# A change to a kernel

A Trainium2 kernel in raw Bass. Each change is traced through the code before it is run; then its result is given, and at the end why.

## The inputs

The reference program's inputs, by name, type and shape:

~~~text
L0_attn_hidden_states: float32 [8, 256, 256]
L0_attn_Wi: float32 [256, 256]
L0_attn_Wf: float32 [256, 256]
L0_attn_Wg: float32 [256, 256]
L0_attn_g_norm_weight: float32 [256]
L0_attn_Wo: float32 [256, 256]
L0_ffn_gate_w: float32 [8, 256]
L0_ffn_router_bias: float32 [8]
L0_ffn_W1: float32 [8, 256, 176]
L0_ffn_W3: float32 [8, 256, 176]
L0_ffn_W2: float32 [8, 176, 256]
L0_ffn_sw1: float32 [352, 256]
L0_ffn_sw3: float32 [352, 256]
L0_ffn_sw2: float32 [256, 352]
L1_attn_Wq: float32 [256, 256]
L1_attn_bq: float32 [256]
L1_attn_Wk: float32 [256, 256]
L1_attn_bk: float32 [256]
L1_attn_Wv: float32 [256, 256]
L1_attn_bv: float32 [256]
L1_attn_Wo: float32 [256, 256]
L1_attn_bo: float32 [256]
L1_ffn_gate_w: float32 [256, 16]
L1_ffn_expert_bias: float32 [16]
L1_ffn_shared_gate_w: float32 [256, 128]
L1_ffn_shared_up_w: float32 [256, 128]
L1_ffn_shared_down_w: float32 [128, 256]
L1_ffn_experts_gate_up: float32 [16, 256, 256]
L1_ffn_experts_down: float32 [16, 128, 256]
~~~

## The kernel

This version passes the check below. Parts that the changes do not touch are left out, as marked.

~~~python
import numpy as np
import concourse.bass as bass
from concourse import mybir
from contextlib import ExitStack
F32 = mybir.dt.float32
F16 = mybir.dt.float16
I32 = mybir.dt.int32
ALU = mybir.AluOpType
ACT = mybir.ActivationFunctionType
AX = mybir.AxisListType
P = 128
D = 256
KD = D // P
# ... lines 14 to 16 left out
T = B * S
NTT = T // P
GT = 4
NG = NTT // GT
GW = GT * P
# ... lines 22 to 24 left out
SCORE_SCALE = 0.5
# ... lines 26 to 35 left out
def macaron_kernel(nc, a, out):
    ctx = ExitStack()
    with ctx:
# ... lines 39 to 42 left out
        X = sb("X", [P, NTT, D])
        XT = sb("XT", [P, KD, T])
        XN = sb("XN", [P, NTT, D])
        ident = sb("ident", [P, P])
        ones = sb("ones", [P, P])
# ... lines 48 to 52 left out
        epsc = sb("epsc", [P, 1])
        w13_at = sb("w13", [P, KD * MOE1.E * 2 * MOE1.H])
        w2_at = sb("w2", [P, MOE1.E * D])
        LAYERS = {}
        for n, m in (("f0", MOE0), ("f1", MOE1)):
            w2 = w2_at[:, :].rearrange("p (k e d) -> p k e d", k=len(m.KH), e=m.E)
            LAYERS[n] = dict(
                m=m,
                router=sb(n + "_router", [P, KD, m.E]),
                bias=sb(n + "_bias", [P, m.E]),
                w13=w13_at[:, 0:KD * m.E * 2 * m.H].rearrange("p (k e h) -> p k e h", k=KD, e=m.E),
                w2=[w2[0:kp, k] for k, kp in enumerate(m.KH)],
                s1=sb(n + "_s1", [P, KD, m.SH]),
                s3=sb(n + "_s3", [P, KD, m.SH]),
                s2=sb(n + "_s2", [P, len(m.KS), D]),
            )
        hw = {n: sb("h_" + n, [P, KD, D]) for n in ("wf", "wi", "wg", "wo")}
        hnorm = sb("h_norm", [P, KD])
        aw = {n: sb("a_" + n, [P, KD, D]) for n in ("wq", "wk", "wv", "wo")}
        abq = sb("a_bq", [P, KD])
        abk = sb("a_bk", [P, KD])
        abv = sb("a_bv", [P, D])
        abo = sb("a_bo", [P, D])
# ... lines 76 to 79 left out
        zeros = sb("zeros", [P, D])
# ... lines 81 to 103 left out
        lgT = c(GW)
# ... lines 105 to 123 left out
        f_lo16 = [c(NTT, P, dt=F16) for _ in range(2)]
        f_hi16 = [c(NTT, 48, dt=F16) for _ in range(2)]
        f_tok16 = [c(NTT, 48, dt=F16) for _ in range(2)]
        f_ge = c(48, MAXE, parts=1)
        marks_end, c.at = c.at, shared_at
        xs = [c(D) for _ in range(R)]
        xsT = [c(KD, P) for _ in range(2)]
        sg = [c(176) for _ in range(2)]
        hh = [c(176) for _ in range(2)]
        hT = [c(2, P) for _ in range(2)]
        ys = [c(D) for _ in range(R)]
# ... lines 135 to 137 left out
        f_empty = c(48)
        f_second = c(48)
        f_rows = c(48, dt=I32)
        f_eidf = c(48, parts=1)
        f_eid = c(48, dt=I32, parts=1)
        f_sg = [c(GW) for _ in range(2)]
        f_HT = [c(3, GW) for _ in range(3)]
        c = Carve()
        g_keep = [c(GW) for _ in range(KD)]
        g_in = [c(GW) for _ in range(KD)]
        g_si = [c(GW) for _ in range(KD)]
        g_t1 = [c(GW) for _ in range(KD)]
        g_o = [c(GW) for _ in range(KD)]
# ... lines 151 to 159 stand in the diff
        vz = c(2, BT, KD * 2 * P)
        pm = [c(2, S) for _ in range(2)]
        pT = [c(2, S) for _ in range(2)]
        fT = c(2, KD, S)
        xTb = c(2, KD, S)
        mx = [c(2) for _ in range(2)]
        nm = [c(2) for _ in range(2)]
        sm = [c(2) for _ in range(2)]
        ri = [c(2) for _ in range(2)]
        bank = [ctx.enter_context(nc.psum_tensor(f"bank{i}", [P, 512], F32)) for i in range(8)]
        x_rows = nc.dram_tensor("slot_rows", (MOE1.TILES * P, D), F32, kind="Internal").ap()
        y_rows = {n: nc.dram_tensor(n + "_result_rows", (2 * T + L["m"].TILES * P, D), F32, kind="Internal").ap()
                  for n, L in LAYERS.items()}
        x_in = [sem(f"x_in{g}") for g in range(NG)]
        loads = {}
        order = [("const", [(ident, a["ident"]), (ones, a["ones"]), (ones16, a["ones16"]),
                            (before16, a["before16"]), (iota, a["iota"]),
                            (tokens16, a["tokens16"]), (spare, a["spare"])])]
        for n in ("f0", "h", "f1", "a"):
            if n in LAYERS:
                L = LAYERS[n]
                order.append((n + "_router", [(L["router"], a[n + "_router"]), (L["bias"], a[n + "_bias"])]))
# ... lines 182 to 184 left out
                for k, kp in enumerate(L["m"].KH):
# ... lines 186 to 188 left out
            elif n == "h":
                order.append(("h", [(hw[k], a["h_" + k]) for k in hw] + [(hnorm, a["h_norm"])]))
# ... lines 191 to 195 left out
        def load_now(eng, name):
            for dst, src in dict(order)[name]:
                full = dst[tuple(slice(None) for _ in dst.shape)]
                eng.dma_start(full, src).then_inc(loads[name][0], 16)
        def loaded(eng, name):
            eng.wait_ge(*loads[name])
# ... lines 202 to 218 left out
        def stage(number, kind, prev):
            totals = dict(stats=NTT, aggr=NG, stdev=NG, rstd=NG, xn=NTT, xT_psum=NTT, xT=NTT)
            mixes = kind in LAYERS
            lists = {}
            if mixes:
                m = LAYERS[kind]["m"]
                nk, tiles = len(m.KS), m.TILES
                totals |= dict(weighted1=NTT, combined1=NTT, slotted=1, rows_out=16 * 2 * NTT, rl_psum=NG, rl_copied=NG, lg_psum=NG, scored=1,
                               route=ROUTE_STEPS, both=1, pos_psum=1, marks=2, map_psum=1, rows=1, experts=1,
                               up=NG * nk, silu=NG * nk, hid=NG * nk, down=NTT, shared_added=NTT)
                totals |= {k: tiles for k in ("r_xT_psum", "r_xT", "r_up", "r_silu", "r_hid", "r_hT_psum",
                                              "r_hT", "r_down", "r_y")}
                lists = dict(row_in=(R, 16 * tiles // R), y_out=(R, 16 * tiles // R), y_in=(NG, 16 * (1 + KD)))
# ... lines 232 to 238 stand in the diff
                totals |= {k: B * HEADS for k in ("s_psum", "mx", "nm", "ri", "pT_psum", "pT")}
            got = {k: count(k, n) for k, n in totals.items()}
            got |= {k: [count(f"{k}{q}", n) for q in range(copies)] for k, (copies, n) in lists.items()}
            got |= dict(kind=kind, prev=prev, mixes=mixes, before_attention=False, x_new=count(f"x_new{number % 2}", NTT))
            return got
        stages, prev = [], None
        for number, kind in enumerate(["f0", "h", "f0", "f1", "a", "f1"]):
            if prev is not None:
                prev["before_attention"] = kind == "a"
            prev = stage(number, kind, prev)
            stages.append(prev)
        out_stored = sem("out_stored")
        def known(j):
            return isinstance(j, int)
        def after(j, n):
            return not known(j) or j >= n
# ... lines 255 to 274 left out
        def back(b, h, n):
            return (b, h - n) if h >= n else (b - 1, h - n + HEADS)
        block = ctx.enter_context(nc.Block())
        @block.sync
        def _(sp):
            x_dram = a["x"].rearrange("(g t p) d -> g p t d", g=NG, p=P)
            def load_x(g):
                sp.dma_start(X[:, g * GT:(g + 1) * GT, :], x_dram[g]).then_inc(x_in[g], 16)
# ... lines 283 to 292 left out
            sp.dma_start(x_rows.rearrange("(n p) d -> p n d", p=P),
                         zeros[:, :].unsqueeze(1).broadcast_to((P, MOE1.TILES, D))).then_inc(rows_set, 16)
# ... lines 295 to 298 left out
            for n, s in enumerate(stages):
# ... lines 300 to 304 left out
                def load_rows(j, q, r):
                    if after(j, R):
                        sp.wait_ge(*s["r_xT_psum"](j - R + 1))
                    sp.dma_start(xs[q], x_rows[bass.ds(j * P, P), :]).then_inc(s["row_in"][q].sem, 16)
# ... lines 309 to 314 left out
                for g in range(NG):
                    sp.dma_start(XN[:, g * GT:(g + 1) * GT, :], first[g]).then_inc(s["y_in"][g].sem, 16)
                    for k in range(KD):
                        sp.dma_start(XT[:, k, g * GW:(g + 1) * GW].rearrange("p (t d) -> p t d", t=GT),
# ... lines 319 to 323 left out
            for g in range(NG):
                sp.wait_ge(*last["x_new"](GT * (g + 1)))
                sp.dma_start(out_t[g], X[:, g * GT:(g + 1) * GT, :]).then_inc(out_stored, 16)
            sp.wait_ge(out_stored, 16 * NG)
        @block.gpsimd
        def _(pool):
            pool.memset(epsc[:, :], EPS).then_inc(eps_set, 1)
            pool.memset(zeros[:, :], 0.0).then_inc(zeros_set, 1)
            pool.wait_ge(rows_set, 16)
            def scatter(dst, idx, src, done):
                pool.indirect_dma_start(out=dst, out_offset=bass.IndirectOffsetOnAxis(ap=idx, axis=0),
                                        in_=src, in_offset=None).then_inc(done.sem, 16)
            def copy_sequence(s, b):
# ... lines 337 to 339 left out
                pool.tensor_copy(xTb[:, b % 2], XT[:, :, b * S:(b + 1) * S]).then_inc(s["xTb"].sem, 1)
            for n, s in enumerate(stages):
# ... lines 342 to 356 left out
                for i in range(NTT):
# ... lines 358 to 366 left out
                    pool.tensor_tensor(X[:, i, :], XN[:, i, :], X[:, i, :], ALU.add).then_inc(s["combined1"].sem, 1)
        @block.scalar
        def _(act):
            act.wait_ge(eps_set, 1)
            def weight(s, g):
                if s is None or not s["mixes"]:
                    return
                act.wait_ge(*s["y_in"][g](16 * (1 + KD)))
                for i in range(GT * g, GT * (g + 1)):
                    act.activation(XN[:, i, :], XN[:, i, :], ACT.Copy,
                                   scale=wts[:, 0, i:i + 1]).then_inc(s["weighted1"].sem, 1)
            def stdev(s, g):
                act.wait_ge(*s["aggr"](g + 1))
                act.activation(sd[:, bass.ds(g * GT, GT)], mv[:, bass.ds(g * GT, GT), 1], ACT.Sqrt,
                               bias=epsc[:, :]).then_inc(s["stdev"].sem, 1)
            def copy_xT(s, g, t, banks=2):
                act.wait_ge(*s["xT_psum"](GT * g + t + 1))
                act.activation(XT[:, :, bass.ds((GT * g + t) * P, P)],
                               bank[t % banks][:, 0:D].rearrange("p (k n) -> p k n", k=KD),
                               ACT.Copy).then_inc(s["xT"].sem, 1)
            def mixture(s):
# ... lines 388 to 390 left out
                def logits(g):
                    act.wait_ge(*s["rl_psum"](g + 1))
                    act.activation(lgT[0:m.E, :], bank[6][0:m.E, :], ACT.Copy).then_inc(s["rl_copied"].sem, 1)
# ... lines 394 to 402 left out
                stdev(s, 0)
                stdev(s, 1)
                for g in range(NG):
                    for t in range(GT):
                        copy_xT(s, g, t)
                    if g + 2 < NG:
                        stdev(s, g + 2)
                    logits(g)
                act.wait_ge(*s["lg_psum"](NG))
                act.activation(f_score[:, 0:NTT * m.E], bank[7][:, 0:NTT * m.E], ACT.Sigmoid).then_inc(s["scored"].sem, 1)
                shared_silu(0, NG * nk)
                def xT(j, q, r):
                    act.wait_ge(*s["r_xT_psum"](j + 1))
                    if after(j, 2):
                        act.wait_ge(*s["r_up"](j - 1))
                    act.activation(xsT[q % 2], bank[q % 2][:, 0:D].rearrange("p (k n) -> p k n", k=KD),
                                   ACT.Copy).then_inc(s["r_xT"].sem, 1)
                def silu(j, q, r):
                    act.wait_ge(*s["r_up"](j + 1))
                    if after(j, 2):
                        act.wait_ge(*s["r_hid"](j - 1))
                    act.activation(sg[q % 2][:, 0:m.H], bank[2 + q % 2][:, 0:m.H], ACT.Silu).then_inc(s["r_silu"].sem, 1)
                def y(j, q, r):
                    act.wait_ge(*s["r_down"](j + 1))
                    if after(j, R):
                        act.wait_ge(*s["y_out"][q](16 * r))
                    act.activation(ys[q], bank[6 + q % 2][:, 0:D], ACT.Copy).then_inc(s["r_y"].sem, 1)
                def step(j, q, r):
                    if not known(j) or j < m.TILES:
                        silu(j, q, r)
                    if not known(j) or j + 2 < m.TILES:
                        xT(j + 2, (q + 2) % R, None)
                    if after(j, 2):
                        y(j - 2, (q - 2) % R, r if q >= 2 else r - 1)
                xT(0, 0, 0)
                xT(1, 1, 0)
                rounds(act, m.TILES, step, more=2)
            def recurrence(s):
# ... lines 441 to 484 stand in the diff
                        copy_xT(s, g, t, banks=1)
                def queries(b, side):
                    act.wait_ge(*s["q_psum"](b + 1))
                    for h in range(HEADS):
                        c, p = h // 2, h % 2
                        r = slice(p * HD, (p + 1) * HD)
                        act.activation(qz[r, side, h, :], bank[1][r, c * S:(c + 1) * S], ACT.Identity,
                                       bias=abq[r, c:c + 1]).then_inc(s["q"].sem, 1)
                def keys(b, side):
                    act.wait_ge(*s["k_psum"](b + 1))
                    for c in range(KD):
                        act.activation(kT[:, side, c, :], bank[1][:, c * S:(c + 1) * S], ACT.Identity,
                                       bias=abk[:, c:c + 1]).then_inc(s["k"].sem, 1)
                def exps(b, h):
                    n = HEADS * b + h
                    act.wait_ge(*s["nm"](n + 1))
                    if after(b, 1) or h >= 2:
                        act.wait_ge(*s["pT_psum"](n - 1))
                    for q in range(BT):
                        act.activation(pm[h % 2][:, q, :], bank[2 + h % 2][:, q * S:(q + 1) * S], ACT.Exp,
                                       scale=SCORE_SCALE, bias=nm[h % 2][:, q:q + 1],
                                       accum_out=sm[h % 2][:, q:q + 1]).then_inc(s["exp"].sem, 1)
                def copy_pT(b, h):
                    n = HEADS * b + h
                    act.wait_ge(*s["pT_psum"](n + 1))
                    if after(b, 1) or h >= 2:
                        act.wait_ge(*s["f_psum"](n - 1))
                    act.activation(pT[h % 2], bank[4 + h % 2][:, :].rearrange("p (k n) -> p k n", k=2),
                                   ACT.Copy).then_inc(s["pT"].sem, 1)
                def features(b, h, side):
                    act.wait_ge(*s["f_psum"](HEADS * b + h + 1))
                    act.activation(fT[:, side, h // 2, :], bank[6][:, (h // 2) * S:(h // 2 + 1) * S],
                                   ACT.Copy).then_inc(s["fT"].sem, 1)
                def step(b, side):
                    for h in range(HEADS):
# ... lines 520 to 525 left out
                        pb, ph = back(b, h, 2)
                        if after(b, 1) or h >= 2:
                            if not known(b) or pb < B:
                                copy_pT(pb, ph)
                        pb, ph = back(b, h, 3)
                        if (after(b, 1) or h >= 3) and ph % 2 and (not known(b) or pb < B):
                            features(pb, ph, side if h >= 3 else 1 - side)
                        if known(b) and (b, h) == (0, 0):
                            stdev(s, 3)
                        if known(b) and b < 2:
                            copy_xT(s, 2 + b, h, banks=1)
                for g in range(NG):
                    weight(s["prev"], g)
                stdev(s, 0)
                stdev(s, 1)
# ... lines 541 to 544 left out
                stdev(s, 2)
# ... lines 546 to 558 left out
        def _(pe):
            loaded(pe, "const")
            def transpose_x(s, g, t, banks=2):
                i = GT * g + t
                pe.wait_ge(*s["xn"](i + 1))
                if i >= banks:
                    pe.wait_ge(*s["xT"](i - banks + 1))
                for k in range(KD):
                    last = pe.transpose(bank[t % banks][:, k * P:(k + 1) * P], XN[:, i, k * P:(k + 1) * P], ident[:, :])
                last.then_inc(s["xT_psum"].sem, 1)
            def mixture(s):
# ... lines 570 to 578 left out
                def logits(g):
                    pe.wait_ge(*s["xT"](GT * (g + 1)))
                    for k in range(KD):
                        last = pe.matmul(bank[6][0:E, :], L["router"][:, k, :], XT[:, k, g * GW:(g + 1) * GW],
                                         start=(k == 0), stop=(k == KD - 1))
                    last.then_inc(s["rl_psum"].sem, 1)
                def shared_up(first, end):
                    for n in range(first, end):
# ... lines 587 to 590 left out
                        for w, b in ((L["s1"], 2), (L["s3"], 4)):
                            for k in range(KD):
                                last = pe.matmul(bank[b + n % 2][0:kp, :], w[:, k, c * P:c * P + kp],
                                                 XT[:, k, g * GW:(g + 1) * GW], start=(k == 0), stop=(k == KD - 1))
                        last.then_inc(s["up"].sem, 1)
                def shared_down(g):
                    pe.wait_ge(*s["hid"](nk * (g + 1)))
                    for t in range(GT):
# ... lines 599 to 601 left out
                        for c, kp in enumerate(m.KS):
                            last = pe.matmul(bank[6 + i % 2][:, 0:D], f_HT[g % 3][0:kp, c, t * P:(t + 1) * P],
# ... lines 604 to 623 left out
                loaded(pe, s["kind"] + "_router")
# ... lines 625 to 631 left out
                loaded(pe, s["kind"] + "_shared")
# ... lines 633 to 641 left out
                def xT(j, q, r):
                    pe.wait_ge(*s["row_in"][q](16 * (r + 1)))
                    if after(j, 2):
# ... lines 645 to 649 left out
                def experts(j, n):
                    back = 2 if after(j, 2) else 0
                    _, held["e"] = nc.values_load_multi_w_load_instructions(
                        f_eid[0:1, bass.ds(j - back, n + back)], engines=(mybir.EngineType.PE,), min_val=0, max_val=E - 1,
                        skip_runtime_bounds_check_because="the vector engine has limited them to the experts")
                    held["first"] = j if known(j) else R - 2
                    held["back"] = back
                def expert(j, q, ago):
                    at = j - held["first"] if known(j) else (q + ago - held["first"]) % R - ago
                    return held["e"][at + held["back"]]
                def up(j, q, r):
                    e = expert(j, q, 0)
                    pe.wait_ge(*s["r_xT"](j + 1))
                    if after(j, 2):
                        pe.wait_ge(*s["r_hid"](j - 1))
                    for k in range(KD):
                        last = pe.matmul(bank[2 + q % 2][:, 0:2 * m.H], xsT[q % 2][:, k, :],
                                         L["w13"][:, k, bass.ds(e, 1), :], start=(k == 0), stop=(k == KD - 1))
                    last.then_inc(s["r_up"].sem, 1)
                def hid(j, q, r):
                    pe.wait_ge(*s["r_hid"](j + 1))
                    if after(j, 2):
                        pe.wait_ge(*s["r_hT"](j - 1))
                    for k, kp in enumerate(m.KH):
# ... lines 674 to 676 left out
                def down(j, q, r):
                    e = expert(j, q, 2)
                    pe.wait_ge(*s["r_hT"](j + 1))
                    if after(j, 2):
                        pe.wait_ge(*s["r_y"](j - 1))
                    for k, kp in enumerate(m.KH):
                        last = pe.matmul(bank[6 + q % 2][:, 0:D], hT[q % 2][0:kp, k, :],
                                         L["w2"][k][:, bass.ds(e, 1), :], start=(k == 0), stop=(k == len(m.KH) - 1))
                    last.then_inc(s["r_down"].sem, 1)
                def step(j, q, r):
                    if not known(j) or j < m.TILES:
                        up(j, q, r)
                    if not known(j) or j + 2 < m.TILES:
                        xT(j + 2, (q + 2) % R, r if q < R - 2 else r + 1)
                    if after(j, 1) and (not known(j) or j - 1 < m.TILES):
                        hid(j - 1, (q - 1) % R, None)
                    if after(j, 2):
                        down(j - 2, (q - 2) % R, None)
                loaded(pe, s["kind"] + "_experts")
                pe.wait_ge(*s["experts"](1))
                xT(0, 0, 0)
                xT(1, 1, 0)
# ... lines 699 to 750 stand in the diff
                def transpose_group(g):
                    for t in range(GT):
                        transpose_x(s, g, t, banks=1)
                def project(b, w, psum):
                    for c in range(KD):
                        for k in range(KD):
                            last = pe.matmul(bank[1][:, c * S:(c + 1) * S], aw[w][:, k, c * P:(c + 1) * P],
                                             XT[:, k, bass.ds(b * S, S)], start=(k == 0), stop=(k == KD - 1))
                    last.then_inc(psum.sem, 1)
                def queries(b):
                    pe.wait_ge(*s["xT"](BT * (b + 1)))
                    if after(b, 1):
                        pe.wait_ge(*s["k"](KD * b))
                    project(b, "wq", s["q_psum"])
                def keys(b):
                    pe.wait_ge(*s["q"](HEADS * (b + 1)))
                    project(b, "wk", s["k_psum"])
                def values(b, side):
                    pe.wait_ge(*s["xTb"](b + 1))
                    if after(b, 3):
                        pe.wait_ge(*s["x_new"](BT * (b - 2)))
                    for t in range(BT):
                        for k in range(KD):
                            last = pe.matmul(bank[7][:, t * D:(t + 1) * D], xTb[:, side, k, t * P:(t + 1) * P],
                                             aw["wv"][:, k, :], start=(k == 0), stop=(k == KD - 1))
                    last.then_inc(s["v_psum"].sem, 1)
                def scores(b, h, side):
# ... lines 778 to 780 left out
                    if after(b, 1) or h >= 2:
# ... lines 782 to 786 left out
                def transpose_weights(b, h):
                    n = HEADS * b + h
                    pe.wait_ge(*s["pm"](BT * (n + 1)))
                    if after(b, 1) or h >= 2:
# ... lines 791 to 796 left out
                def features(b, h, side):
# ... lines 798 to 801 left out
                    if h % 2 == 0 and (after(b, 1) or h):
# ... lines 803 to 807 left out
                    last.then_inc(s["f_psum"].sem, 1)
                def project_out(b, side):
# ... lines 810 to 812 left out
                    for t in range(BT):
                        for c in range(KD):
                            last = pe.matmul(bank[7][:, t * D:(t + 1) * D], fT[:, side, c, t * P:(t + 1) * P],
                                             aw["wo"][:, c, :], start=(c == 0), stop=(c == KD - 1))
                    last.then_inc(s["o_psum"].sem, 1)
                def step(b, side):
                    for h in range(HEADS):
# ... lines 820 to 829 left out
                        pb, ph = back(b, h, 2)
                        if (after(b, 1) or h >= 2) and (not known(b) or pb < B):
                            transpose_weights(pb, ph)
                        pb, ph = back(b, h, 3)
                        if (after(b, 1) or h >= 3) and (not known(b) or pb < B):
                            features(pb, ph, side if h >= 3 else 1 - side)
                        if h == 3 and after(b, 1):
                            project_out(b - 1, 1 - side)
                        if known(b) and b < 2:
                            transpose_x(s, 2 + b, h, banks=1)
# ... lines 840 to 854 left out
        def _(dve):
            def x_tile(g, t):
                return X[:, bass.ds(GT * g + t, 1), :].rearrange("p a d -> p (a d)")
            def combine(s, g):
                dve.wait_ge(*s["y_in"][g](16 * (1 + KD)))
                for i in range(GT * g, GT * (g + 1)):
                    dve.wait_ge(*s["combined1"](i + 1))
                    x = X[:, i, :].rearrange("p (k d) -> p k d", k=KD)
                    dve.scalar_tensor_tensor(x, XT[:, :, i * P:(i + 1) * P], wts[:, 1, i:i + 1], x,
                                             ALU.mult, ALU.add).then_inc(s["x_new"].sem, 1)
            def moments(s, g):
                if s["prev"] is None:
                    dve.wait_ge(x_in[g], 16)
                else:
                    if s["prev"]["mixes"]:
                        combine(s["prev"], g)
                    dve.wait_ge(*s["prev"]["x_new"](GT * (g + 1)))
                for i in range(GT * g, GT * (g + 1)):
                    dve.bn_stats(st[:, i, :], X[:, i, :]).then_inc(s["stats"].sem, 1)
                for i in range(GT * g, GT * (g + 1)):
                    dve.wait_ge(*s["stats"](i + 1))
                    last = dve.bn_aggr(mv[:, i, :], st[:, i, :])
                last.then_inc(s["aggr"].sem, 1)
            def normalise(s, g):
                span = slice(GT * g, GT * (g + 1))
                dve.wait_ge(*s["stdev"](g + 1))
                dve.reciprocal(rs[:, span], sd[:, span]).then_inc(s["rstd"].sem, 1)
                dve.wait_ge(*s["rstd"](g + 1))
                for i in range(GT * g, GT * (g + 1)):
                    dve.tensor_scalar(XN[:, i, :], X[:, i, :], mv[:, i, 0:1], rs[:, i:i + 1],
                                      ALU.subtract, ALU.mult).then_inc(s["xn"].sem, 1)
            def norm(s, g):
                moments(s, g)
                normalise(s, g)
            def mixture(s):
# ... lines 890 to 893 left out
                def chain(ins):
                    steps[0] += 1
                    ins.then_inc(s["route"].sem, 1)
# ... lines 897 to 904 left out
                def choices():
                    dve.wait_ge(*s["scored"](1))
                    loaded(dve, s["kind"] + "_router")
                    chain(dve.tensor_tensor(sel, score, L["bias"][:, :].unsqueeze(1).broadcast_to((P, NTT, E)), ALU.add))
                    number = numbers.unsqueeze(1).broadcast_to((P, NTT, E))
                    for k in range(2):
# ... lines 911 to 917 left out
                        if k == 0:
                            chain(dve.scalar_tensor_tensor(sel, oh[0], -BIG, sel, ALU.mult, ALU.add))
                    chain(dve.memset(f_m16[:, NTT * E:(NTT + 1) * E], 0.0))
                    dve.tensor_tensor(f_m16[:, 0:NTT * E].rearrange("p (t e) -> p t e", e=E), oh[0], oh[1],
                                      ALU.add).then_inc(s["both"].sem, 1)
                def weights():
                    for k in range(2):
                        chain(dve.tensor_tensor(tmp, oh[k], score, ALU.mult))
                        chain(dve.tensor_reduce(f_top[:, k, :], tmp, AX.X, ALU.add))
                    chain(dve.tensor_tensor(f_sum, f_top[:, 0, :], f_top[:, 1, :], ALU.add))
                    if s["kind"] == "f0":
                        chain(dve.tensor_scalar(f_sum, f_sum, 1e-12, None, ALU.max))
                    else:
                        chain(dve.tensor_scalar(f_sum, f_sum, 1e-20, None, ALU.add))
                    chain(dve.reciprocal(f_sum, f_sum))
                    for k in range(2):
                        chain(dve.scalar_tensor_tensor(wts[:, k, :], f_top[:, k, :], 0.5, f_sum, ALU.mult, ALU.mult))
                def places():
# ... lines 936 to 939 left out
                    chain(dve.tensor_scalar(f_cnt[:, 0:E], total, float(P - 1), None, ALU.add))
                    chain(dve.tensor_scalar(tiles_i, f_cnt[:, 0:E], 7, None, ALU.arith_shift_right))
                    chain(dve.tensor_copy(tiles_f, tiles_i))
                    chain(dve.tensor_tensor_scan(cum, ones[:, 0:E], tiles_f, 0.0, ALU.mult, ALU.add))
                    chain(dve.tensor_tensor(base, cum, tiles_f, ALU.subtract))
                    chain(dve.tensor_scalar(base, base, float(P), None, ALU.mult))
                    chain(dve.tensor_tensor(pos, p0, base.unsqueeze(1).broadcast_to((P, NTT, E)), ALU.add))
                    for k in range(2):
                        chain(dve.tensor_tensor(tmp, oh[k], pos, ALU.mult))
                        chain(dve.tensor_reduce(f_slotf[:, k, :], tmp, AX.X, ALU.add))
                    flat = "p a b -> p (a b)"
                    si, sf = slots[:, :, :].rearrange(flat), f_slotf.rearrange(flat)
                    dve.tensor_copy(si, sf).then_inc(s["slotted"].sem, 1)
                def split_slots():
                    flat = "p a b -> p (a b)"
                    si = slots[:, :, :].rearrange(flat)
                    dve.wait_ge(*s["slotted"](1))
                    chain(dve.tensor_scalar(f_hi.rearrange(flat), si, 7, None, ALU.arith_shift_right))
                    chain(dve.tensor_scalar(f_lo.rearrange(flat), si, P - 1, None, ALU.bitwise_and))
                    chain(dve.tensor_copy(f_hif.rearrange(flat), f_hi.rearrange(flat)))
                    chain(dve.tensor_copy(f_lof.rearrange(flat), f_lo.rearrange(flat)))
                def mark(k):
                    chain(dve.tensor_tensor(f_hi16[k][:, :, 0:NT], iota[:, 0:NT].unsqueeze(1).broadcast_to((P, NTT, NT)),
                                            f_hif[:, k, :].unsqueeze(2).broadcast_to((P, NTT, NT)), ALU.is_equal))
                    chain(dve.tensor_tensor(f_tok16[k][:, :, 0:NT], f_hi16[k][:, :, 0:NT],
                                            tokens16[:, :].unsqueeze(2).broadcast_to((P, NTT, NT)), ALU.mult))
# ... lines 966 to 968 left out
                def tile_experts():
# ... lines 970 to 972 left out
                    chain(dve.tensor_reduce(f_eidf[:, 0:NT], ge, AX.X, ALU.add))
                    dve.tensor_scalar(f_eid[:, 0:NT], f_eidf[:, 0:NT], float(E - 1), None, ALU.min).then_inc(s["experts"].sem, 1)
                def rows():
# ... lines 976 to 979 left out
                    chain(dve.tensor_tensor(full, both[:, 0, :], both[:, 1, :], ALU.add))
                    chain(dve.scalar_tensor_tensor(empty, full, 0.0, spare[:, 0:NT], ALU.is_equal, ALU.mult))
                    chain(dve.tensor_scalar(second, both[:, 1, :], 0.0, float(T), ALU.is_gt, ALU.mult))
                    chain(dve.scalar_tensor_tensor(full, full, -1.0, second, ALU.add, ALU.add))
                    dve.tensor_tensor(f_rows[:, 0:NT], full, empty, ALU.add).then_inc(s["rows"].sem, 1)
                def shared_hidden(first, end):
                    for n in range(first, end):
# ... lines 987 to 991 left out
                        dve.tensor_tensor(f_HT[g % 3][0:kp, c, :], f_sg[n % 2][0:kp, :], bank[4 + n % 2][0:kp, :],
                                          ALU.mult).then_inc(s["hid"].sem, 1)
                def shared_add(g):
                    for t in range(GT):
                        i = GT * g + t
                        dve.wait_ge(*s["down"](i + 1))
                        dve.scalar_tensor_tensor(X[:, i, :], bank[6 + i % 2][:, 0:D], 0.5, X[:, i, :],
                                                 ALU.mult, ALU.add).then_inc(s["shared_added"].sem, 1)
                moments(s, 0)
                moments(s, 1)
                for g in range(NG):
                    normalise(s, g)
                    if g + 2 < NG:
                        moments(s, g + 2)
# ... lines 1006 to 1025 left out
                def hid(j, q, r):
                    dve.wait_ge(*s["r_silu"](j + 1))
                    if after(j, 2):
                        dve.wait_ge(*s["r_hT_psum"](j - 1))
                    dve.tensor_tensor(hh[q % 2][:, 0:m.H], sg[q % 2][:, 0:m.H], bank[2 + q % 2][:, m.H:2 * m.H],
                                      ALU.mult).then_inc(s["r_hid"].sem, 1)
                def hidT(j, q, r):
                    dve.wait_ge(*s["r_hT_psum"](j + 1))
                    if after(j, 2):
                        dve.wait_ge(*s["r_down"](j - 1))
                    for k, kp in enumerate(m.KH):
                        last = dve.tensor_copy(hT[q % 2][0:kp, k, :], bank[4 + q % 2][0:kp, k * P:(k + 1) * P])
                    last.then_inc(s["r_hT"].sem, 1)
                def step(j, q, r):
                    if after(j, 1):
                        hidT(j - 1, (q - 1) % R, None)
                    if not known(j) or j < NT:
                        hid(j, q, r)
                rounds(dve, NT, step, more=1)
            def add_out(s, g, first_bank, scale=None):
                for t in range(GT):
                    dve.wait_ge(*s["o_psum"](GT * g + t + 1))
                    psum = bank[first_bank + t % 2][:, 0:D]
                    if scale is None:
                        ins = dve.tensor_tensor(x_tile(g, t), psum, x_tile(g, t), ALU.add)
                    else:
                        ins = dve.scalar_tensor_tensor(x_tile(g, t), psum, scale[:, t:t + 1], x_tile(g, t),
# ... lines 1053 to 1066 stand in the diff
                        for b in range(GW // S):
                            seq = slice(b * S, (b + 1) * S)
                            last = dve.tensor_tensor_scan(g_o[c][:, seq], g_keep[c][:, seq], g_t1[c][:, seq], 0.0,
# ... lines 1070 to 1098 stand in the diff
                    normalise(s, g)
                    span = slice(GT * g, GT * (g + 1))
                    dve.wait_ge(*s["xn"](GT * (g + 1)))
                    dve.tensor_tensor(X[:, span, :], X[:, span, :], abo[:, :].unsqueeze(1).broadcast_to((P, GT, D)),
                                      ALU.add).then_inc(s["bo"].sem, 1)
                def values(b, side):
                    dve.wait_ge(*s["v_psum"](b + 1))
                    if after(b, 2):
                        dve.wait_ge(*s["f_psum"](HEADS * (b - 1)))
                    for p in range(2):
                        dve.tensor_tensor(
                            vz[:, side].rearrange("p t (c n) -> p t c n", c=KD)[:, :, :, p * (P + HD):p * (P + HD) + HD],
                            bank[7][:, :].rearrange("p (t c h d) -> p t c h d", t=BT, c=KD, h=2)[:, :, :, p, :],
                            abv[:, :].rearrange("p (c h d) -> p c h d", c=KD, h=2)[:, :, p, :]
                            .unsqueeze(1).broadcast_to((P, BT, KD, HD)), ALU.add).then_inc(s["v"].sem, 1)
                def maxima(b, h):
                    n = HEADS * b + h
                    dve.wait_ge(*s["s_psum"](n + 1))
                    dve.tensor_reduce(mx[h % 2], bank[2 + h % 2][:, :].rearrange("p (q n) -> p q n", q=BT),
                                      AX.X, ALU.max).then_inc(s["mx"].sem, 1)
                    dve.wait_ge(*s["mx"](n + 1))
                    if after(b, 1) or h >= 2:
                        dve.wait_ge(*s["exp"](BT * (n - 1)))
                    dve.tensor_scalar(nm[h % 2], mx[h % 2], -SCORE_SCALE, None, ALU.mult).then_inc(s["nm"].sem, 1)
                def weights(b, h):
                    n = HEADS * b + h
                    dve.wait_ge(*s["exp"](BT * (n + 1)))
                    dve.reciprocal(ri[h % 2], sm[h % 2]).then_inc(s["ri"].sem, 1)
                    dve.wait_ge(*s["ri"](n + 1))
                    for q in range(BT):
                        dve.tensor_scalar(pm[h % 2][:, q, :], pm[h % 2][:, q, :], ri[h % 2][:, q:q + 1], None,
                                          ALU.mult).then_inc(s["pm"].sem, 1)
                def add_out(b):
                    dve.wait_ge(*s["o_psum"](b + 1))
                    dve.wait_ge(*s["bo"](NG))
                    for t in range(BT):
                        x = X[:, bass.ds(BT * b + t, 1), :].rearrange("p a d -> p (a d)")
                        dve.tensor_tensor(x, bank[7][:, t * D:(t + 1) * D], x, ALU.add).then_inc(s["x_new"].sem, 1)
                def step(b, side):
                    for h in range(HEADS):
# ... lines 1139 to 1142 left out
                        pb, ph = back(b, h, 1)
                        if (after(b, 1) or h >= 1) and (not known(b) or pb < B):
                            weights(pb, ph)
                        if known(b) and (b, h) == (0, 0):
                            moments(s, 3)
                        if known(b) and (b, h) == (0, 1):
                            rest(s, 3)
                    if after(b, 1):
                        add_out(b - 1)
                moments(s, 0)
                moments(s, 1)
                rest(s, 0)
                rest(s, 1)
                moments(s, 2)
# ... lines 1157 to 1170 left out
def constants():
    k = np.arange(P)
    return {
        "ident": np.eye(P, dtype=np.float32),
        "ones": np.ones((P, P), np.float32),
        "ones16": np.ones((P, P), np.float16),
# ... lines 1177 to 1181 left out
def kernel(**inputs):
# ... lines 1183 to 1192 left out
    arrays = dict(constants())
    arrays["x"] = np.ascontiguousarray(v["L0_attn_hidden_states"].reshape(T, D))
# ... lines 1195 to 1209 left out
    for n, src in (("wf", "Wf"), ("wi", "Wi"), ("wg", "Wg"), ("wo", "Wo")):
# ... lines 1211 to 1216 left out
    arrays["a_bv"] = np.broadcast_to(v[at + "bv"], (P, D)).copy()
    arrays["a_bo"] = np.broadcast_to(v[at + "bo"], (P, D)).copy()
# ... lines 1219 to 1225 left out
~~~

## The check

Each version is built for the chip and then run in the instruction-level simulator with its race detector on. The run must end, and the outputs must be finite and agree with the reference within bounds. A version can fail by a data race, a semaphore race, a deadlock, NaN or inf, wrong values, a read of memory that it has not written, or a refusal by the build. The simulator fills memory that was never written with NaN and refuses most reads of bytes that still belong to an earlier tile. The race detector takes semaphore waits and drains, with what follows from them, as order. Queue order serves between TensorE's matmuls and transposes, except in the row-tile case below; on another engine it does not order a compute instruction's write after an earlier compute instruction's read, whatever the distance. It also counts as data races, when nothing orders them, two engines on one PSUM bank and 32-partition quadrant, reads included; two matmuls from different row tiles of one tiling mode into one bank and quadrant; and two Pool instructions in which different Q7 cores both read or both write the same 16 partitions, the cores being counted from each operand's start partition. A wait on an engine's compute instruction covers its earlier compute instructions. Most reads of SBUF or PSUM bytes last written under another tensor's name are refused, padding included.

## Change 1, to the kernel above

~~~diff
--- before.py
+++ after.py
@@ -151,9 +151,9 @@
         g_so = [c(GW) for _ in range(KD)]
         g_sq = [c(GW) for _ in range(KD)]
         g_gw = [c(GW) for _ in range(KD)]
-        g_ms = c(GT)
-        g_rms = [c(GT) for _ in range(NG)]
-        g_t = c(KD, GW)
+        g_ms = c(NTT)
+        g_rms = c(NTT)
+        g_t = c(2, KD, GW)
         c = Carve()
         qz = c(2, HEADS, S)
         kT = c(2, KD, S)
@@ -232,7 +232,7 @@
             elif kind == "h":
                 totals |= {k: KD * NG for k in ("f_psum", "i_psum", "g_psum", "keep", "in_", "si", "sq", "t1",
                                                 "t2", "scan", "gw", "so", "t3", "t")}
-                totals |= dict(ms_psum=NG, ms=NG, rms=NG, o_psum=NTT)
+                totals |= dict(ms_psum=NG, ms=NG // 2, rms=NG // 2, o_psum=NTT)
             else:
                 totals |= dict(q_psum=B, q=B * HEADS, k_psum=B, k=B * KD, xTb=B, v_psum=B, v=2 * B,
                                f_psum=B * HEADS, fT=B * KD, o_psum=B, bo=NG, exp=B * 2 * HEADS, pm=B * 2 * HEADS)
@@ -441,44 +441,48 @@
                 def first(g):
                     for c in range(KD):
                         n = KD * g + c
+                        f, i, gate = (bank[2 + (3 * n + k) % 4][:, :] for k in range(3))
                         act.wait_ge(*s["f_psum"](n + 1))
-                        if after(g, 1):
+                        if g:
                             act.wait_ge(*s["scan"](n - KD + 1))
-                        act.activation(g_keep[c], bank[2][:, :], ACT.Sigmoid).then_inc(s["keep"].sem, 1)
-                        act.activation(g_in[c], bank[2][:, :], ACT.Sigmoid, scale=-1.0).then_inc(s["in_"].sem, 1)
+                        act.activation(g_keep[c], f, ACT.Sigmoid).then_inc(s["keep"].sem, 1)
+                        act.activation(g_in[c], f, ACT.Sigmoid, scale=-1.0).then_inc(s["in_"].sem, 1)
                         act.wait_ge(*s["i_psum"](n + 1))
-                        act.activation(g_si[c], bank[3][:, :], ACT.Sigmoid).then_inc(s["si"].sem, 1)
+                        act.activation(g_si[c], i, ACT.Sigmoid).then_inc(s["si"].sem, 1)
                         act.wait_ge(*s["g_psum"](n + 1))
-                        if after(g, 1):
+                        if g:
                             act.wait_ge(*s["ms_psum"](g))
-                        act.activation(g_sq[c], bank[4][:, :], ACT.Square).then_inc(s["sq"].sem, 1)
-                def mean_square(g):
-                    act.wait_ge(*s["ms_psum"](g + 1))
-                    if g:
-                        act.wait_ge(*s["rms"](g))
-                    act.activation(g_ms, bank[5][:, 0:GT], ACT.Sqrt, scale=1.0 / D, bias=epsc[:, :]).then_inc(s["ms"].sem, 1)
+                        act.activation(g_sq[c], gate, ACT.Square).then_inc(s["sq"].sem, 1)
+                        if g:
+                            act.wait_ge(*s["t"](n - KD + 1))
+                        act.activation(g_gw[c], gate, ACT.Copy, scale=hnorm[:, c:c + 1]).then_inc(s["gw"].sem, 1)
+                def mean_squares(half):
+                    act.wait_ge(*s["ms_psum"](2 * half + 2))
+                    act.activation(g_ms[:, 2 * GT * half:2 * GT * (half + 1)], bank[1][:, 2 * GT * half:2 * GT * (half + 1)],
+                                   ACT.Sqrt, scale=1.0 / D, bias=epsc[:, :]).then_inc(s["ms"].sem, 1)
                 def second(g):
                     for c in range(KD):
                         n = KD * g + c
                         act.wait_ge(*s["scan"](n + 1))
-                        if after(g, 1):
+                        if g:
                             act.wait_ge(*s["t"](n - KD + 1))
                         act.activation(g_so[c], g_o[c], ACT.Sigmoid).then_inc(s["so"].sem, 1)
+                loaded(act, "h")
                 for g in range(NG):
                     weight(s["prev"], g)
-                stdev(s, 0)
-                stdev(s, 1)
-                for t in range(GT):
-                    copy_xT(s, 0, t)
+                for g in range(NG):
+                    stdev(s, g)
+                    if g < 2:
+                        for t in range(GT):
+                            copy_xT(s, g, t, banks=1)
                 for g in range(NG):
                     first(g)
-                    if g + 1 < NG:
+                    if g in (0, 1):
                         for t in range(GT):
-                            copy_xT(s, g + 1, t)
-                    mean_square(g)
-                    if g + 2 < NG:
-                        stdev(s, g + 2)
+                            copy_xT(s, g + 2, t, banks=1)
                     second(g)
+                    if g % 2:
+                        mean_squares(g // 2)
             def attention(s):
                 def copy_group(g):
                     for t in range(GT):
@@ -699,52 +703,49 @@
                 rounds(pe, m.TILES, step, more=2, ahead=experts)
             def recurrence(s):
                 loaded(pe, "h")
+                def transpose_group(g):
+                    for t in range(GT):
+                        transpose_x(s, g, t, banks=1)
                 def project(g):
                     pe.wait_ge(*s["xT"](GT * (g + 1)))
                     for c in range(KD):
                         n = KD * g + c
-                        for w, b, psum, used in (("wf", 2, s["f_psum"], s["in_"]), ("wi", 3, s["i_psum"], s["t1"]),
-                                                 ("wg", 4, s["g_psum"], s["gw"])):
-                            if after(g, 1) or c:
-                                pe.wait_ge(*used(n))
-                            for k in range(KD):
-                                last = pe.matmul(bank[b][:, :], hw[w][:, k, c * P:(c + 1) * P],
-                                                 XT[:, k, bass.ds(g * GW, GW)], start=(k == 0), stop=(k == KD - 1))
+                        for k, (w, psum) in enumerate((("wf", s["f_psum"]), ("wi", s["i_psum"]), ("wg", s["g_psum"]))):
+                            m = 3 * n + k
+                            if m >= 4:
+                                pe.wait_ge(*(s["in_"], s["t1"], s["gw"])[(m - 4) % 3]((m - 4) // 3 + 1))
+                            for kk in range(KD):
+                                last = pe.matmul(bank[2 + m % 4][:, :], hw[w][:, kk, c * P:(c + 1) * P],
+                                                 XT[:, kk, g * GW:(g + 1) * GW], start=(kk == 0), stop=(kk == KD - 1))
                             last.then_inc(psum.sem, 1)
                 def squares(g):
-                    if g:
-                        pe.wait_ge(*s["ms"](g))
+                    if g == 2:
+                        pe.wait_ge(*s["ms"](1))
                     pe.wait_ge(*s["sq"](KD * (g + 1)))
                     for t in range(GT):
                         for c in range(KD):
-                            last = pe.matmul(bank[5][:, t:t + 1], g_sq[c][:, t * P:(t + 1) * P], ones[:, 0:1],
+                            last = pe.matmul(bank[1][:, GT * g + t:GT * g + t + 1], g_sq[c][:, t * P:(t + 1) * P], ones[:, 0:1],
                                              start=(c == 0), stop=(c == KD - 1))
                     last.then_inc(s["ms_psum"].sem, 1)
                 def project_out(g):
                     pe.wait_ge(*s["t"](KD * (g + 1)))
                     for t in range(GT):
                         i = GT * g + t
-                        if after(g, 1) or t >= 2:
+                        if i >= 2:
                             pe.wait_ge(*s["x_new"](i - 1))
                         for c in range(KD):
-                            last = pe.matmul(bank[6 + t % 2][:, 0:D], g_t[:, c, t * P:(t + 1) * P], hw["wo"][:, c, :],
+                            last = pe.matmul(bank[6 + t % 2][:, 0:D], g_t[:, g % 2, c, t * P:(t + 1) * P], hw["wo"][:, c, :],
                                              start=(c == 0), stop=(c == KD - 1))
                         last.then_inc(s["o_psum"].sem, 1)
-                def group(g):
-                    for t in range(GT):
-                        transpose_x(s, g, t)
-                    project(g)
-                    squares(g)
-                for t in range(GT):
-                    transpose_x(s, 0, t)
+                transpose_group(0)
+                transpose_group(1)
                 for g in range(NG):
                     project(g)
+                    if g < 2:
+                        transpose_group(g + 2)
+                    squares(g)
                     if g:
                         project_out(g - 1)
-                    if g + 1 < NG:
-                        for t in range(GT):
-                            transpose_x(s, g + 1, t)
-                    squares(g)
                 project_out(NG - 1)
             def attention(s):
                 loaded(pe, "a")
@@ -1053,14 +1054,11 @@
                                                        ALU.mult, ALU.add)
                     ins.then_inc(s["x_new"].sem, 1)
             def recurrence(s):
-                loaded(dve, "h")
                 def front(g):
                     for c in range(KD):
                         n = KD * g + c
                         dve.wait_ge(*s["si"](n + 1))
-                        dve.tensor_tensor(g_t1[c], g_si[c], bank[3][:, :], ALU.mult).then_inc(s["t1"].sem, 1)
-                        dve.wait_ge(*s["sq"](n + 1))
-                        dve.tensor_scalar(g_gw[c], bank[4][:, :], hnorm[:, c:c + 1], None, ALU.mult).then_inc(s["gw"].sem, 1)
+                        dve.tensor_tensor(g_t1[c], g_si[c], bank[2 + (3 * n + 1) % 4][:, :], ALU.mult).then_inc(s["t1"].sem, 1)
                         dve.wait_ge(*s["t1"](n + 1))
                         dve.tensor_tensor(g_t1[c], g_t1[c], g_in[c], ALU.mult).then_inc(s["t2"].sem, 1)
                         dve.wait_ge(*s["t2"](n + 1))
@@ -1070,29 +1068,34 @@
                                                           ALU.mult, ALU.add)
                         last.then_inc(s["scan"].sem, 1)
                 def back(g):
-                    dve.wait_ge(*s["ms"](g + 1))
-                    dve.reciprocal(g_rms[g], g_ms).then_inc(s["rms"].sem, 1)
-                    dve.wait_ge(*s["rms"](g + 1))
                     for c in range(KD):
                         n = KD * g + c
                         dve.wait_ge(*s["so"](n + 1))
                         dve.tensor_tensor(g_so[c], g_o[c], g_so[c], ALU.mult).then_inc(s["t3"].sem, 1)
                         dve.wait_ge(*s["t3"](n + 1))
-                        if after(g, 1):
-                            dve.wait_ge(*s["o_psum"](GT * g))
-                        dve.tensor_tensor(g_t[:, c, :], g_so[c], g_gw[c], ALU.mult).then_inc(s["t"].sem, 1)
-                norm(s, 0)
-                norm(s, 1)
+                        dve.wait_ge(*s["gw"](n + 1))
+                        if g >= 2:
+                            dve.wait_ge(*s["o_psum"](GT * (g - 1)))
+                        dve.tensor_tensor(g_t[:, g % 2, c, :], g_so[c], g_gw[c], ALU.mult).then_inc(s["t"].sem, 1)
+                def scales(half):
+                    span = slice(2 * GT * half, 2 * GT * (half + 1))
+                    dve.wait_ge(*s["ms"](half + 1))
+                    dve.reciprocal(g_rms[:, span], g_ms[:, span]).then_inc(s["rms"].sem, 1)
+                    dve.wait_ge(*s["rms"](half + 1))
+                moments(s, 0)
+                for g in range(NG):
+                    if g + 1 < NG:
+                        moments(s, g + 1)
+                    normalise(s, g)
                 for g in range(NG):
                     front(g)
-                    if g:
-                        add_out(s, g - 1, 6, g_rms[g - 1])
-                    if g + 2 < NG:
-                        moments(s, g + 2)
+                    if g >= 2:
+                        add_out(s, g - 2, 6, g_rms[:, GT * (g - 2):GT * (g - 1)])
                     back(g)
-                    if g + 2 < NG:
-                        normalise(s, g + 2)
-                add_out(s, NG - 1, 6, g_rms[NG - 1])
+                    if g % 2:
+                        scales(g // 2)
+                add_out(s, NG - 2, 6, g_rms[:, GT * (NG - 2):GT * (NG - 1)])
+                add_out(s, NG - 1, 6, g_rms[:, GT * (NG - 1):GT * NG])
             def attention(s):
                 loaded(dve, "a")
                 def rest(s, g):
~~~

### Trace

1. Hunks in order.
 - Buffers: `g_ms` becomes `c(NTT)`, `g_rms` becomes one `c(NTT)`, and `g_t` becomes `c(2, KD, GW)`.
 - Totals: `ms` and `rms` drop to `NG // 2`.
 - ScalarE: projections rotate over banks 2 to 5, `g_gw` is now written here, `mean_squares(half)` reads bank 1, and `copy_xT` uses bank 0 only.
 - TensorE: transposes use bank 0, `project` uses rotated banks, `squares` writes bank 1 columns `GT * g + t`, and `project_out` reads `g_t[:, g % 2]`. The loop order also changes.
 - VectorE: `gw` is removed, `scales(half)` is added, and `add_out` trails by two groups.

2. Sizes. `stdev(s, 3)` and `copy_xT(s, 2 + b, ...)` for b < 2 fit NG = 4. With GT = 4 that gives NTT = 16, GW = 512, KD = 2. The `g_` carve grows by 12 + 0 + 1024 fp32, which is 4144 bytes. The carve's limit is in left-out lines, so no total can be formed. The mixture's carve alone has `f_HT` at 4608 and `f_sg` at 1024 words plus many more, so no overflow shows.

3. Does the bank rotation lose a reader? Use m = 3n + k lives in bank 2 + m % 4.
 - m = 4 (n = 1, k = 1, bank 2) waits `in_(1)`. `keep` and `in_` of n = 0 read bank 2, both on ScalarE with `in_` later, so the wait covers both.
 - m = 5 (bank 3) waits `t1(1)`, and `t1` itself waits `si(1)`, so both readers of the `i` projection are covered.
 - m = 6 (bank 4) waits `gw(1)`, which follows `sq(1)` on ScalarE.
 - The last, m = 23 (bank 5), waits index 19: type 1, `t1(7)`. Use 19 is n = 6, k = 1, bank 5, which matches.
 The reader expressions `bank[2 + (3 * n + k) % 4]` and `bank[2 + (3 * n + 1) % 4]` agree with the writer.

4. Is `g_gw` overwritten while VectorE reads it? In trip g = 1, c = 0 (n = 2), ScalarE waits `t(1)`, the multiply that read `g_gw[0]` in group 0. VectorE's new read has `dve.wait_ge(*s["gw"](n + 1))`. The scale `hnorm[:, c:c + 1]` is a per-partition pointer, and `loaded(act, "h")` was added for it. Both directions are ordered.

5. Bank 1. `squares(0)` and `squares(1)` fill columns 0 to 7, `mean_squares(0)` waits `ms_psum(2)`, and `squares(2)` waits `ms(1)`. `mean_squares(1)` waits `ms_psum(4)`. Each column's start/stop pair finishes before the next column starts, so the flag clearing that the Trainium skill's PSUM page describes (bits of the whole bank, data kept) breaks no open sum. The next stage's transpose into bank 1 waits `xn`, behind a `stdev` that ScalarE issues after `mean_squares(1)`, and a wait on that engine covers the earlier read.

6. Bank 0 transposes. For i >= 1 TensorE waits `xT(i)`, so each copy precedes the next write. Groups 0 and 1 are copied before `first(0)`, and group 2 after it. TensorE issues `project(0)` before `transpose_group(2)`. For m = 4 it needs `in_(1)`, which `first(0)` supplies without group 2. For m = 5 it needs `t1(1)`, from `front(0)`, which follows all normalisation. Normalisation needs `stdev` 0 to 3, all ahead of `first(0)`. That start runs through.

7. The loops together. The queues after the prologue are:
 - TensorE: project 0, transpose 2, squares 0, project 1, transpose 3, squares 1, project_out 0, project 2, squares 2, project_out 1, and so on.
 - ScalarE: first 0, copies 2, second 0, first 1, copies 3, second 1, mean_squares 0, first 2, and so on.
 - VectorE: front 0, back 0, front 1, back 1, scales 0, front 2, add_out 0, back 2, and so on.
 `back(0)` gives `t(2)` and `back(1)` gives `t(4)`. Their `o_psum` wait is only for g >= 2. `scales(0)` waits `ms(1)`, which needs squares 0 and 1, both ahead of project_out 0. All of this proceeds.

8. Can `project_out(0)` finish? It waits `t(2)`, which is met. Tiles i = 0 and 1 go to banks 6 and 7 with no `x_new` wait. At t = 2, i = 2, the line `if i >= 2: pe.wait_ge(*s["x_new"](i - 1))` asks for `x_new(1)`. In this stage the only increment is `ins.then_inc(s["x_new"].sem, 1)` in `add_out`. `add_out(s, 0, ...)` is called under `if g >= 2:` in trip g = 2, after `front(2)`.

9. Can `front(2)` finish first? Its first wait is `s["si"](5)` (n = 4). ScalarE raises that in `first(2)`, after `act.wait_ge(*s["f_psum"](5))`. `f_psum(5)` comes from TensorE's `project(2)`. TensorE issues `project(2)` in trip g = 2, behind the whole of `project_out(0)`, which belongs to trip g = 1 (`if g: project_out(g - 1)`). So TensorE waits on VectorE's `x_new(1)`, VectorE on ScalarE's `si(5)`, and ScalarE on TensorE's `f_psum(5)`.

10. Could `x_new(1)` be met by an older increment? The counter is `count(f"x_new{number % 2}", NTT)`. The `h` stage is number 1, the first of odd parity, and stage 0 uses `x_new0`. No earlier stage leaves a value there. In the removed order, TensorE issued `project(g)` before `project_out(g - 1)`, and VectorE ran `add_out(g - 1)` straight after `front(g)`, so the two banks could drain. The extra group of lag removed that drain, while banks 6 and 7 still hold only two of the four tiles. The doubled `g_t` does not help, because it buffers the input of `project_out` and not its PSUM output.

11. Remaining places. `g_t` half reuse: `back(2)` waits `o_psum(4)` and `back(3)` waits `o_psum(8)`, which covers the reads. `g_sq` waits `ms_psum(g)`, and `g_so` waits `t(n - KD + 1)`. `add_out` slices `g_rms` by group and then `scale[:, t:t + 1]`, which gives the right columns. No race or illegal operand shows before the stall.

12. Weighing: one cycle stands, independent of timing, reached in the second stage at tile i = 2 of `project_out(0)`. No fault certain to be met earlier was found. The forecast is a deadlock among TensorE, VectorE and ScalarE.

Verdict before the run: it deadlocks (chance of passing: 3 in 100).

### Result

The version deadlocked.

~~~text
DeadlockException: Deadlock detected!
simulate(): machine quiescent with 33 timeline(s) still parked — deadlock:
  core 0 I-1009: parked on SemWait { wait: SyncWait { sync_type: semaphore, id: 126, ant_name: Some("slotted"), wait_mode: sem_ge_imm, wait_value: Some(2), wait_reg: None }, receive_overhead_ns: 8 }
  core 0 I-2418: parked on SemWait { wait: SyncWait { sync_type: semaphore, id: 174, ant_name: Some("f_psum"), wait_mode: sem_ge_imm, wait_value: Some(5), wait_reg: None }, receive_overhead_ns: 4 }
  core 0 I-245: parked on SemWait { wait: SyncWait { sync_type: semaphore, id: 127, ant_name: Some("rows_out"), wait_mode: sem_ge_imm, wait_value: Some(1024), wait_reg: None }, receive_overhead_ns: 0 }
  core 0 I-5277: parked on SemWait { wait: SyncWait { sync_type: semaphore, id: 192, ant_name: Some("x_new1"), wait_mode: sem_ge_imm, wait_value: Some(1), wait_reg: None }, receive_overhead_ns: 29 }
  core 0 I-9920: parked on SemWait { wait: SyncWait { sync_type: semaphore, id: 179, ant_name: Some("si"), wait_mode: sem_ge_imm, wait_value: Some(5), wait_reg: None }, receive_overhead_ns: 7 }
[cut]
~~~

## Trying a fix

Steps 8 and 9 found it: I-5277 (`x_new1`, 1), I-9920 (`si`, 5) and I-2418 (`f_psum`, 5) form their cycle; the message is cut. `add_out(g - 1)` must precede the next projection's consumer. Moving it, after `scales` in odd trips, keeps halved square roots.

~~~diff
--- before.py
+++ after.py
@@ -1090,10 +1090,10 @@
                 for g in range(NG):
                     front(g)
-                    if g >= 2:
-                        add_out(s, g - 2, 6, g_rms[:, GT * (g - 2):GT * (g - 1)])
+                    if g and g % 2 == 0:
+                        add_out(s, g - 1, 6, g_rms[:, GT * (g - 1):GT * g])
                     back(g)
                     if g % 2:
                         scales(g // 2)
-                add_out(s, NG - 2, 6, g_rms[:, GT * (NG - 2):GT * (NG - 1)])
+                        add_out(s, g - 1, 6, g_rms[:, GT * (g - 1):GT * g])
                 add_out(s, NG - 1, 6, g_rms[:, GT * (NG - 1):GT * NG])
             def attention(s):
~~~

`scales(0)` needs only `squares(1)`, issued before `project_out(0)`, so `add_out(0)` then drains banks 6 and 7 before `front(2)`. `add_out(1)` uses reciprocals already made; groups 2 and 3 follow `scales(1)`. Every tile is still added once, with unchanged counts and space. No second cycle appears in the recount. The remaining risk is a race or ordering fault in left-out lines that the early deadlock hid. Chance of passing: 88 in 100.

The patched version passed the check.

The run confirms that the cycle is gone and that the moved adds pass the race detector; no chip ran it. The patch cures the fault and gives up the two-group lag of `add_out(0)` and `add_out(1)`; `add_out(2)` keeps its place on VectorE, between `scales(1)` and `add_out(3)`. "needs only `squares(1)`" is too narrow: `mean_squares(0)` also stands behind `second(1)`. "must precede" names one cure: issuing `project_out` later on TensorE was not tried.

## Why change 1 failed

The rule comes from the code: two PSUM banks take a four-tile group, so the drain of its first two tiles may not wait for work queued behind the fill on TensorE. Before the change each group's reciprocal was made in its own `back(g)`, so `add_out(g - 1)` had its scale by the next trip.

Each engine has its own instruction stream and these semaphore waits are unsatisfiable, so a chip would hang too (not run).

The trace in hindsight. The forecast was right, by the real cause. Steps 8 and 9 decided it, and step 10 rightly ruled out an older increment.

Recounted: m = 23 waits for `t1(7)` on bank 5; the carve grows by 1036 words, 4144 bytes; `back(2)` and `back(3)` wait for `o_psum` 4 and 8. All agree.

Step 2 left the space total open because the limit is in left-out lines. The build accepted the version, which settles that doubt. The patched version keeps the bank rotation, the bank 1 columns and the `g_gw` move that steps 3 to 5 closed, and it passed with them.

To carry over. When a change lets the reader of a PSUM bank ring trail its writer by another group, count the banks against the tiles of one group, then check that no drain the fill waits for itself waits for work the writer's engine issues after the blocked fill.
